# PSUM bank used for the layer-1 bias product in the start-up phase of a hand-synchronised GNN block

A Trainium2 kernel in raw Bass, reviewed for correctness before it was run.

## The reference

~~~python
import numpy as np
import jax
import jax.numpy as jnp
def _softmax(x, axis=-1):
    return jax.nn.softmax(x, axis=axis)
def _gelu(x):
    return jax.nn.gelu(x, approximate=True)
def _silu(x):
    return jax.nn.silu(x)
def _sigmoid(x):
    return jax.nn.sigmoid(x)
def _layernorm(x, axis=-1, eps=1e-05):
    m = jnp.mean(x, axis=axis, keepdims=True)
    v = jnp.var(x, axis=axis, keepdims=True)
    return (x - m) / jnp.sqrt(v + eps)
def _scatter_add(tgt, idx, src, axis=0):
    return tgt.at[idx].add(src)
def _segment_sum(src, seg, n):
    return jax.ops.segment_sum(src, seg, n)
kernel_name = 'mk_gnn_preln_d1_gnn_r8_10062d'
def setup_inputs(seed: int=0):
    np.random.seed(seed)
    _w = jnp.asarray
    def _rec_inputs():
        import jax
        import jax.numpy as jnp
        _gk = jax.random.key(seed)
        x = -0.0003713 + 1 * jax.random.normal(jax.random.fold_in(_gk, 1), (6250, 256), jnp.float32)
        _s = jax.random.randint(jax.random.fold_in(_gk, 2), (50000,), 0, 6250, jnp.int32)
        _d = jax.random.randint(jax.random.fold_in(_gk, 3), (50000,), 0, 6250, jnp.int32)
        _loop = jnp.arange(6250, dtype=jnp.int32)
        src = jnp.concatenate([_s, _d, _loop])
        dst = jnp.concatenate([_d, _s, _loop])
        _o = jnp.argsort(dst, stable=True)
        src = src[_o]
        dst = dst[_o]
        edge_attr_96 = -4.21973e-05 + 0.999841 * jax.random.normal(jax.random.fold_in(_gk, 12), (106250, 96), jnp.float32)
        return (x, src, dst, edge_attr_96)
    x, src, dst, edge_attr_96 = _rec_inputs()
    def _L0_gnn_setup():
        import jax, jax.numpy as jnp
        import numpy as np
        N_NODES = 6250
        N_EDGES = 100000
        EDGE_F = 96
        NODE_F = 256
        GLOB_F = 64
        HIDDEN = 1024
        N_GRAPHS = 8
        MLP_IN = NODE_F + 3 * EDGE_F + GLOB_F
        key = jax.random.key(seed)
        ks = jax.random.split(key, 9)
        x = jax.random.normal(ks[0], (N_NODES, NODE_F), dtype=jnp.float32)
        edge_attr = jax.random.normal(ks[1], (N_EDGES, EDGE_F), dtype=jnp.float32)
        u = jax.random.normal(ks[2], (N_GRAPHS, GLOB_F), dtype=jnp.float32)
        W1 = jax.random.normal(ks[3], (MLP_IN, HIDDEN), dtype=jnp.float32) * (1.0 / np.sqrt(MLP_IN))
        b1 = jax.random.normal(ks[4], (HIDDEN,), dtype=jnp.float32) * 0.01
        W2 = jax.random.normal(ks[5], (HIDDEN, NODE_F), dtype=jnp.float32) * (1.0 / np.sqrt(HIDDEN))
        b2 = jax.random.normal(ks[6], (NODE_F,), dtype=jnp.float32) * 0.01
        edge_index = jax.random.randint(ks[7], (2, N_EDGES), 0, N_NODES, dtype=jnp.int64 if jax.config.jax_enable_x64 else jnp.int32)
        batch = jnp.sort(jax.random.randint(ks[8], (N_NODES,), 0, N_GRAPHS, dtype=jnp.int32))
        return {'x': x, 'edge_attr': edge_attr, 'u': u, 'W1': W1, 'b1': b1, 'W2': W2, 'b2': b2, 'edge_index': edge_index, 'batch': batch}
    _L0_gnn_all = _L0_gnn_setup()
    _L0_gnn_in = {k: v for k, v in _L0_gnn_all.items() if k in ('u', 'W1', 'b1', 'W2', 'b2')}
    del _L0_gnn_all
    return {'x': x, 'src': src, 'dst': dst, 'edge_attr_96': edge_attr_96, 'L0_gnn_u': _L0_gnn_in['u'], 'L0_gnn_W1': _L0_gnn_in['W1'], 'L0_gnn_b1': _L0_gnn_in['b1'], 'L0_gnn_W2': _L0_gnn_in['W2'], 'L0_gnn_b2': _L0_gnn_in['b2']}
def reference(x, src, dst, edge_attr_96, L0_gnn_u, L0_gnn_W1, L0_gnn_b1, L0_gnn_W2, L0_gnn_b2):
    import jax
    import jax.numpy as jnp
    def _L0_gnn_ref(x, edge_attr, u, W1, b1, W2, b2, edge_index, batch):
        import jax, jax.numpy as jnp
        import numpy as np
        N_NODES = 6250
        N_EDGES = 100000
        EDGE_F = 96
        NODE_F = 256
        GLOB_F = 64
        HIDDEN = 1024
        N_GRAPHS = 8
        MLP_IN = NODE_F + 3 * EDGE_F + GLOB_F
        col = edge_index[1]
        n = x.shape[0]
        out1 = jax.ops.segment_sum(edge_attr, col, num_segments=n)
        cnt = jax.ops.segment_sum(jnp.ones((edge_attr.shape[0], 1), edge_attr.dtype), col, num_segments=n)
        out2 = jax.ops.segment_max(edge_attr, col, num_segments=n)
        out2 = jnp.where(cnt > 0, out2, jnp.zeros_like(out2))
        out3 = out1 / jnp.maximum(cnt, 1.0)
        h = jnp.concatenate([x, out1, out2, out3, u[batch]], axis=1)
        h = jax.nn.relu(h @ W1 + b1) @ W2 + b2
        return h + x
    edge_index = jnp.stack([src, dst])
    batch0 = jnp.zeros((6250,), jnp.int32)
    h = jnp.maximum(_layernorm(x, axis=-1), 0.0)
    x = x + _L0_gnn_ref(h, edge_attr_96, L0_gnn_u, L0_gnn_W1, L0_gnn_b1, L0_gnn_W2, L0_gnn_b2, edge_index, batch0)
    return x
_drawn_inputs = setup_inputs
def setup_inputs(seed=0):
    import zlib
    import numpy as np
    out = dict(_drawn_inputs(seed))
    spreads = {}
    factors = {'L0_gnn_b1': 8.0, 'L0_gnn_b2': 8.0}
    for name, (base, spread) in spreads.items():
        noise = np.random.default_rng([zlib.crc32(name.encode()), seed]).standard_normal(out[name].shape)
        drawn = base * np.exp(spread * noise) if base else spread * noise
        out[name] = jnp.asarray(drawn.astype(out[name].dtype))
    for name, factor in factors.items():
        out[name] = (out[name] * factor).astype(out[name].dtype)
    return out
~~~

## The kernel before

This version failed with a data race:

~~~text
PsumBankConflict: PSUM bank conflict (core 0): PE WRITE(l1ps1) and the earlier DVE READ(l1ps1) both use PSUM bank 1, partitions 0-31, and nothing orders them: the earlier instruction is DVE instruction #133 and engine PE is only synchronized with DVE instructions through #131. Two engines may not access one 2048-byte PSUM bank within the same 32-partition quadrant at the same time, reads included and whether or not their bytes overlap (here partitions 0-127 on DVE and 0-127 on PE): the bank is one single-ported RAM per partition and the hardware does not arbitrate. On trn2 the NEFF runs to completion and NRT reports TRAINIUM_NC_ERROR_TYPE_PSUM_COLLISION (NRT_EXEC_COMPLETED_WITH_ERR, code 1004), a colliding read can return corrupted data and a colliding Activation or DVE write is mostly dropped; measured for every pairing of a PE write, an Activation read or write and a DVE read or write in one block, clean across quadrants and across banks. Order the two with a semaphore wait, or put them on different banks. (neuron-cc's scheduler fences such pairs, in a pass concourse does not run; Tile serializes the accesses to each PSUM bank.)
Prior Instruction I-7094 : DVE TensorTensor wait:S[bias_ps]>=1 out=[dt.float32@b1e_set:[[8, 128], [1, 8]]] in=[dt.float32@l1ps1_set:[[512, 128], [1, 8]], dt.float32@b1c_set:[[8, 128], [1, 8]]] op=AluOpType.add  update:S[bias_set]++1
[cut]
~~~

Parts that the change does not touch are left out, as marked.

~~~python
import itertools
import concourse.bass as bass
from concourse import mybir
P = 128
def gnn_block(nc, x, dst, edge, u, W1, b1, W2, b2, out):
    f32, f32r, i32, bf16 = mybir.dt.float32, mybir.dt.float32r, mybir.dt.int32, mybir.dt.bfloat16
    ALU, ACT, AX = mybir.AluOpType, mybir.ActivationFunctionType, mybir.AxisListType
    N, D = x.shape
    NE, F = edge.shape
    G = u.shape[1]
    H = W1.shape[1]
    HC = H // P
    K = D + 3 * F
    assert K + G == W1.shape[0]
    KC = K // P
    KR = K - KC * P
    CAT = KC * P + 3 * KR
    FMAX = 3.3895e38
    EPS = 1e-5
    PER = -(-N // P)
    TWICE = PER * P - N
    LOW = [2, 2, 5, 5, 8, 8, 9, 9, 10, 10, 10, 10, 10, 10, 11, 11, 12, 12, 12, 12, 13, 13, 13, 13, 14, 14, 14, 14, 15, 15, 15, 15,
           15, 15, 15, 15, 16, 16, 16, 16, 17, 17, 17, 17, 18, 18, 18, 18, 20]
    CAP = [15, 15, 15, 15, 16, 16, 17, 17, 17, 17, 17, 17, 18, 18, 19, 19, 19, 19, 19, 19, 20, 20, 20, 20, 21, 21, 21, 21, 22, 22,
           22, 22, 23, 23, 24, 24, 24, 24, 25, 25, 27, 27, 28, 28, 29, 31, 32, 35, 40]
    assert len(LOW) == len(CAP) == PER
    BATCHES = [[(4, 5)], [(6, 7)], [(8, 9), (44,)], [(10, 11), (45,)], [(12, 13), (46,)], [(14, 15), (47,)], [(16, 17), (48,)],
               [(18, 19), (42, 43)], [(20, 21), (40, 41)], [(22, 23), (38, 39)], [(24, 25), (36, 37)], [(26, 27), (34, 35)],
               [(28, 29), (32, 33)], [(0, 1), (2, 3)], [(30, 31)]]
    NB = len(BATCHES)
    NCH = NB * HC
# ... lines 32 to 44 left out
    NG = len(groups)
    assert all(len(gs) <= 2 for gs in BATCHES)
    ELL, ES = 56, 26
    assert all(n * (k1 + k2) <= ELL and n * k2 <= ES for _, n, k1, k2, _, _ in groups)
    MASKED = 4
    assert all(k2 <= k1 or a < MASKED for a, _, k1, k2, _, _ in groups)
    KM = max(k2 for _, _, _, k2, _, _ in groups)
    XS = 4
    WARM = 26
# ... lines 54 to 58 left out
    SC = 850
    SR = NE // SC
    STEP = 50
    SPR = SC // STEP
    NS = NE // STEP
    assert SR * SC == NE and SR <= P and SPR * STEP == SC and NS * STEP == NE
    WIN = 21 * STEP
    MEAN = NE // N
# ... lines 67 to 70 left out
    ON_ACT = list(range(1, 45, 2))
    ON_DVE = [q for q in range(PER + 1) if q not in ON_ACT]
    ROW = 250
    NROW = NE // ROW
    assert NROW * ROW == NE
    def sbuf(name, shape, dt=f32):
        return nc.alloc_sbuf_tensor(name, shape, dt)
    w1h, w1l = sbuf("w1h", [P, KC, H], f32r), sbuf("w1l", [P, KC, H], f32r)
    w1r = sbuf("w1r", [3 * KR, H], f32r)
    w2h, w2l = sbuf("w2h", [P, HC, D], f32r), sbuf("w2l", [P, HC, D], f32r)
    b1e = sbuf("b1e", [P, HC])
    b2b = sbuf("b2b", [P, D])
    inh = [sbuf(f"inh{i}", [P, KC, 4 * P], f32r) for i in range(2)]
# ... lines 84 to 91 left out
    SLOT = (ELL + ES) * F
# ... lines 93 to 116 left out
    raw2 = xrf[:, 2 * 4 * D:4 * 4 * D].rearrange("p (c d) -> p c d", d=D)
    assert HC * D == 2 * 4 * D and H == 2 * 4 * P
    w1u = es[1][0:G, 0:H]
    u0, b1c = sbuf("u0", [G, 1]), sbuf("b1c", [P, HC])
    junkd, junka = ([catf[:, a + 304 * i:a + 304 * (i + 1)] for i in range(2)] for a in (1216, 1824))
    warm = sbuf("warm", [P, 2])
# ... lines 123 to 141 left out
    def psum(name, shape):
        return nc.alloc_psum_tensor(name, shape, f32)
    l1ps = [psum(f"l1ps{i}", [P, 4 * P]) for i in range(2)]
    yps = [psum(f"yps{i}", [P, 2 * D]) for i in range(4)]
    tps, tpr = psum("tps", [P, 4 * P]), psum("tpr", [P, 4 * P])
    S = nc.alloc_semaphore
# ... lines 148 to 151 left out
    thr_ready, act_counts, dve_counts = S("thr_ready"), S("act_counts"), S("dve_counts")
    w_hi, w_lo, w_pool, bias_ps, bias_set = S("w_hi"), S("w_lo"), S("w_pool"), S("bias_ps"), S("bias_set")
    e_step, warm_up = S("e_step"), S("warm_up")
    idx_ready, mask_ready, bad_ready, bad_ps, bad_step, flag_ready = (S(n) for n in
# ... lines 156 to 168 left out
    dstp = nc.dram_tensor("dstp", [NS + WIN // STEP, STEP], i32, kind="Internal").ap()
    gsum = nc.dram_tensor("gsum", [N, F], f32, kind="Internal").ap()
    gmax = nc.dram_tensor("gmax", [N, F], f32, kind="Internal").ap()
    gcnt = nc.dram_tensor("gcnt", [N, 1], f32, kind="Internal").ap()
    dst_row = dst.rearrange("(r c) -> r c", c=ROW)
    dst_sd = dst.rearrange("(r c) -> r c", c=SC)
    XUSES = [[b for b in range(NB) if b % XS == i] for i in range(XS)]
# ... lines 176 to 181 left out
    def ybank(b, j):
        return yps[b % 2 * 2 + j // 2]
    def ks(j):
        return slice(j * P, (j + 1) * P)
    EARLY = 8
    assert max(BATCHES[0][0] + BATCHES[1][0]) < EARLY and min(BATCHES[0][0] + BATCHES[1][0]) >= MASKED
    assert width(0) == width(1) == 2 and len(groups) > 2 and g_of[1] == [1]
    def trans_at(b, k):
        return HC - 1 if b == 1 else (2, 3, 5, 6)[k]
    def trans_bank(b, k):
        return yps[2 + b] if b < 2 and k == 1 else tps
    with nc.Block() as block:
        @block.sync
        def _(sp):
# ... lines 196 to 198 left out
            sp.dma_start(dstp[NS:NS + WIN // STEP, :], tail[:, :]).then_inc(dstp_in, 16)
            sp.dma_start(sd[0:SR - 1, SC:SC + 1], dst_sd[1:SR, 0:1], allow_slow_non_contiguous=True).then_inc(seam_in, 16)
            sp.wait_ge(win_in, 16)
            for c in range(0, KC, 2):
# ... lines 203 to 205 left out
            sp.dma_start(raw2, W2.rearrange("(c p) d -> p c d", p=P)).then_inc(w2_in, 16)
            sp.dma_start(w1u, W1[K:K + G, :]).then_inc(c_in, 16)
            sp.dma_start(u0[:, :], u[0:1, :].rearrange("a g -> g a"), allow_slow_non_contiguous=True).then_inc(c_in, 16)
            sp.dma_start(b1c[:, :], b1.rearrange("(c p) -> p c", p=P), allow_slow_non_contiguous=True).then_inc(c_in, 16)
            sp.dma_start(b2b[:, :], b2.rearrange("(a d) -> a d", a=1).broadcast_to([P, D])).then_inc(c_in, 16)
            sp.wait_ge(flag_ready, 1)
            general = sp.value_load(flag[0:1, 0:1], min_val=0, max_val=1)
            with sp.If(general > 0):
                for p, gout in enumerate((gsum, gmax)):
                    with sp.Fori(0, NROW) as r:
                        sp.wait_ge(g_used, r + (p * NROW + 1))
                        sp.dma_start(gdst, dst_row[bass.ds(r, 1), :]).then_inc(g_in, 16)
                        sp.dma_start(eT[0:F, :], edge[bass.ds(r * ROW, ROW), :].rearrange("e f -> f e"), allow_slow_non_contiguous=True).then_inc(g_in, 16)
                    sp.wait_ge(g_done, p + 1)
                    sp.dma_start(gout.rearrange("n f -> f n"), nodeT[0:F, :], allow_slow_non_contiguous=True).then_inc(g_out, 16)
                    if p == 0:
                        sp.dma_start(gcnt.rearrange("n a -> a n"), nodeT[F:F + 1, :], allow_slow_non_contiguous=True).then_inc(g_out, 16)
                    sp.wait_ge(g_out, 32 + p * 16)
        @block.gpsimd
        def _(pool):
            kw = dict(allow_small_or_imprecise_dtypes=True)
            pool.iota(brow[:, 0:P - 1], pattern=[[PER, P - 1]], base=0, channel_multiplier=0, **kw)
            pool.memset(brow[:, P - 1:P], float(N - PER))
# ... lines 229 to 321 left out
        def _(act):
# ... lines 323 to 342 left out
            def mask(g, piece=0, pieces=1):
                a, n, k1, k2, _, _ = groups[g]
                if g == 0:
                    act.wait_ge(mask_ready, 1)
                if g == 1 and piece == 0:
                    act.wait_ge(bias_ps, 1)
                if g == 2:
                    act.wait_ge(mask_ready, 2)
                if piece == 0:
                    act.wait_ge(ell_in[g % 2], ell_count(g))
                for at in range(n * k2 * piece // pieces, n * k2 * (piece + 1) // pieces):
                    j, e = at // k2, at % k2
                    src = (j * (k1 + k2) + k1 + e) * F
                    last = act.activation(es[g % 2][:, at * F:(at + 1) * F], ell[g % 2][:, src:src + F], ACT.Copy, scale=mk[:, a + j, e:e + 1])
                if piece == pieces - 1 or g == 0:
                    last.then_inc(masked, 1)
            def relu(C):
                cols = width(C // HC) * P
                m = C % HC
                act.wait_ge(l1_done, C + 1)
                act.wait_ge(lo_done, max(C - 1, 0))
                act.activation(hf[C % 2][:, 0:cols], l1ps[C % 2][:, 0:cols], ACT.Relu, bias=b1e[:, m:m + 1])
                act.wait_ge(l2_done, max(C - 2, 0))
                act.activation(hh[C % 3][:, 0:cols], l1ps[C % 2][:, 0:cols], ACT.Relu, bias=b1e[:, m:m + 1]).then_inc(hi_done, 1)
            def norm(b, k):
                old = before_in_slot(b, k)
                if k == 0:
                    act.wait_ge(ln_done, b + 1)
                    if b:
                        act.wait_ge(xb_done, b)
                if old is not None:
                    act.wait_ge(trans_done, old + 1)
                act.activation(cat[:, k, 0:D], xr[:, b % XS, k, :], ACT.Relu, bias=off[:, b % 2, k:k + 1], scale=rs[:, b % 2, k:k + 1]).then_inc(h_done, 1)
            def means(g):
                a, n, _, _, k, t = groups[g]
                act.wait_ge(tree_done, g + 1)
                for j in range(n):
                    c, sc = cat[:, k + j, :], rc[:, a + j:a + j + 1]
                    act.activation(c[:, D + 2 * F:KC * P], c[:, D:D + F - KR], ACT.Copy, scale=sc)
                    act.activation(c[:, KC * P:CAT].rearrange("p (r k) -> p r k", k=KR), c[:, None, D + F - KR:D + F].broadcast_to([P, 3, KR]),
                                   ACT.Copy, scale=sc).then_inc(outs_done, 1)
            def in_hi(b, k):
                act.wait_ge(trans_done, t_of[b][k] + 1)
                if k == 0 and b >= 2:
                    act.wait_ge(l1_done, (b - 1) * HC)
                act.activation(inh[b % 2][:, :, ks(k)], trans_bank(b, k)[:, :].rearrange("p (c n) -> p c n", n=P), ACT.Copy).then_inc(hiT_done, 1)
            def rem_in_hi(b):
                n = width(b)
                act.wait_ge(trans_done, t_of[b][-1] + 1)
                act.activation(inr[b % 2][:, 0:n * P], tpr[0:3 * KR, 0:n * P], ACT.Copy).then_inc(rem_hi, 1)
            def groups_in(b):
                return g_of[b] if b < NB else []
            def in_high(b, k):
                if b < NB and k < width(b):
                    in_hi(b, k)
                    if k == width(b) - 1:
                        rem_in_hi(b)
            mask(0, 0, 2)
            root(0)
            norm(0, 0)
            norm(0, 1)
            means(0)
            in_high(0, 0)
            in_high(0, 1)
            mask(1, 0, 2)
            act.wait_ge(bias_set, 1)
            relu(0)
            mask(1, 1, 2)
            relu(1)
            root(1)
            relu(2)
            relu(3)
            relu(4)
            norm(1, 0)
            norm(1, 1)
            relu(5)
            mask(2, 0, 2)
            means(1)
            relu(6)
            relu(7)
            in_high(1, 0)
            in_high(1, 1)
            mask(2, 1, 2)
            root(2)
            mask(3)
            for s in range(1, NB):
                b = s + 1
                n, gs, ahead = width(b) if b < NB else 0, groups_in(b), groups_in(b + 1)
                for m in range(HC):
                    if m == 1:
                        for k in range(min(n, 1)):
                            norm(b, k)
                    if m == 2:
                        for k in range(1, min(n, 2)):
                            norm(b, k)
                        if n:
                            means(gs[0])
                    if m == 3:
                        in_high(b, 0)
                        for k in range(2, n):
                            norm(b, k)
                    if m == 4:
                        in_high(b, 1)
                    if m == 5 and len(gs) > 1:
                        means(gs[1])
                    if m == 6:
                        in_high(b, 2)
                    if m == 7:
                        in_high(b, 3)
                    relu(s * HC + m)
                    if m == 0 and len(gs) > 1:
                        mask(gs[1], 1, 2)
                    if m == 6 and ahead:
                        root(b + 1)
                    if 4 <= m < 7 and ahead:
                        mask(ahead[0], m - 4, 3)
                    if m == 7 and len(ahead) > 1:
                        mask(ahead[1], 0, 2)
        @block.tensor
        def _(pe):
            pe.wait_ge(consts, 1)
            pe.wait_ge(coarse, 1)
            for r in range(SPR):
                last = pe.matmul(l1ps[0][:, 0:1], gcmp[:, r, :], ones_b[:, :], start=(r == 0), stop=(r == SPR - 1))
            last.then_inc(counted, 1)
            pe.wait_ge(c_in, 64)
            for m in range(HC):
                last = pe.matmul(l1ps[1][:, m:m + 1], w1u[:, ks(m)], u0[:, :], start=True, stop=True)
            last.then_inc(bias_ps, 1)
            pe.wait_ge(bad_ready, 1)
            pe.matmul(yps[3][0:1, 0:2], ones_f[:, :], bad[:, :], start=True, stop=True).then_inc(bad_ps, 1)
            def transposes(b, k):
                t = t_of[b][k]
                g = next(g for g in g_of[b] if groups[g][5] <= t < groups[g][5] + groups[g][1])
                pe.wait_ge(over_done, g + 1)
                pe.wait_ge(h_done, t + 1)
                pe.wait_ge(outs_done, t + 1)
                if t >= 2 or trans_bank(b, k) is tps and t:
                    pe.wait_ge(loT_done, t if trans_bank(b, k) is tps else t_of[b][0])
                for c in range(KC):
                    pe.transpose(trans_bank(b, k)[:, ks(c)], cat[:, k, ks(c)], ident[:, :])
                if k == 0 and b:
                    pe.wait_ge(rem_lo, b)
                pe.transpose(tpr[0:3 * KR, ks(k)], cat[:, k, KC * P:CAT], ident[:, :]).then_inc(trans_done, 1)
            def layer1(C):
                b, m = C // HC, C % HC
                cols = width(b) * P
                if m == 0:
                    pe.wait_ge(hiT_done, t_of[b][-1] + 1)
                if C >= 2:
                    pe.wait_ge(hi_done, C - 1)
                ps = l1ps[C % 2][:, 0:cols]
                for wt in (w1h, w1l):
                    if C == 0 and wt is w1l:
                        pe.wait_ge(w_pool, 2)
                    for c in range(KC):
                        if C == 0 and wt is w1l and c == 2:
                            pe.wait_ge(w_lo, 1)
                        pe.matmul(ps, wt[:, c, ks(m)], inh[b % 2][:, c, 0:cols], start=(c == 0 and wt is w1h), stop=False)
                if m == 0:
                    pe.wait_ge(loT_done, t_of[b][-1] + 1)
                for c in range(KC):
                    pe.matmul(ps, w1h[:, c, ks(m)], inl[b % 2][:, c, 0:cols], start=False, stop=False)
                if m == 0:
                    pe.wait_ge(rem_lo, b + 1)
                if C == 0:
                    pe.wait_ge(w_lo, 2)
                pe.matmul(ps, w1r[:, ks(m)], inr[b % 2][:, 0:cols], start=False, stop=True).then_inc(l1_done, 1)
            def layer2(C):
                b, m = C // HC, C % HC
                n = width(b)
                if m == 0:
                    if b >= 2:
                        pe.wait_ge(evac_done, evac_count(b - 2))
                pe.wait_ge(hi_done, C + 1)
                for j in range(n):
                    for wt in (w2h, w2l):
                        pe.matmul(ybank(b, j)[:, j % 2 * D:(j % 2 + 1) * D], hh[C % 3][:, ks(j)], wt[:, m, :],
                                  start=(m == 0 and j % 2 == 0 and wt is w2h), stop=False, skip_group_check=True)
                pe.wait_ge(lo_done, C + 1)
                for j in range(n):
                    last = pe.matmul(ybank(b, j)[:, j % 2 * D:(j % 2 + 1) * D], hl[C % 3][:, ks(j)], w2h[:, m, :],
                                     start=False, stop=(m == HC - 1), skip_group_check=True)
                last.then_inc(l2_done, 1)
            pe.wait_ge(w_pool, 1)
            pe.wait_ge(warm_up, 1)
            for _ in range(WARM):
                pe.matmul(yps[3][:, 0:2 * P], w1h[:, 0, 0:P], w1h[:, 1, 0:2 * P], start=True, stop=True)
            transposes(0, 0)
            transposes(0, 1)
            for C in range(NCH):
                s, m = C // HC, C % HC
                if C == 0:
                    pe.wait_ge(w_hi, 2)
                if C == 2:
                    pe.wait_ge(w_hi, 3)
                    pe.wait_ge(w_lo, 3)
                if C == HC:
                    layer2(C - 2)
                layer1(C)
                if C >= 2 and C != HC:
                    layer2(C - 2)
                for k in range(width(s + 1) if s + 1 < NB else 0):
                    if trans_at(s + 1, k) == m:
                        transposes(s + 1, k)
            for C in range(NCH - 2, NCH):
                layer2(C)
        @block.vector
        def _(dve):
            V = dve
            step = itertools.count(1)
            V.sem_inc(g_used, 1)
            dve.wait_ge(consts, 1)
            dve.wait_ge(sd_in, 16)
            V.tensor_tensor(out=gcmp, in0=brow[:, None, :].broadcast_to([SR, SPR, P]),
                            in1=sd[0:SR, 0:SC].rearrange("p (r c) -> p r c", c=STEP)[:, :, 0:1].broadcast_to([SR, SPR, P]), op=ALU.is_gt).then_inc(coarse, 1)
            dve.wait_ge(consts, 2)
            V.tensor_scalar(out=lim[:, :], in0=pid[:, :], scalar1=float(P - 1), scalar2=float(TWICE), op0=ALU.is_equal, op1=ALU.mult).then_inc(dve_step, 1)
            dve.wait_ge(dve_step, next(step))
            V.tensor_scalar(out=thr[:, :], in0=thr[:, :], scalar1=lim[:, 0:1], scalar2=None, op0=ALU.subtract).then_inc(dve_step, 1)
            dve.wait_ge(dve_step, next(step))
            V.tensor_scalar(out=thrh[:, :], in0=thr[:, :], scalar1=-0.5, scalar2=None, op0=ALU.add).then_inc(thr_ready, 1)
            V.tensor_scalar(out=ident[:, :], in0=wiota[:, :], scalar1=pid[:, 0:1], scalar2=None, op0=ALU.is_equal).then_inc(dve_step, 1)
            dve.wait_ge(dve_step, next(step))
            dve.wait_ge(counted, 1)
            V.tensor_scalar(out=rowi[:, :], in0=l1ps[0][:, 0:1], scalar1=-1.0, scalar2=0.0, op0=ALU.add, op1=ALU.max).then_inc(row_ready, 1)
            V.tensor_scalar(out=rowf[:, :], in0=l1ps[0][:, 0:1], scalar1=-1.0, scalar2=0.0, op0=ALU.add, op1=ALU.max).then_inc(dve_step, 1)
            dve.wait_ge(dve_step, next(step))
            V.tensor_scalar(out=wstart[:, :], in0=rowf[:, :], scalar1=float(STEP), scalar2=None, op0=ALU.mult)
            dve.wait_ge(consts, 3)
            V.tensor_scalar(out=lorow[:, :], in0=lorow[:, :], scalar1=0.0, scalar2=None, op0=ALU.max).then_inc(e_step, 1)
            V.tensor_tensor(out=t1[:, :], in0=lowrow[:, :], in1=caprow[:, :], op=ALU.subtract).then_inc(t1_step, 1)
            V.tensor_scalar(out=last1[:, :], in0=lowrow[:, :], scalar1=-1.0, scalar2=float(NE), op0=ALU.mult, op1=ALU.add)
            V.memset(badw[:, 1:4, :], 0.0)
            dve.wait_ge(t1_step, 1)
            dve.wait_ge(e_step, 1)
            V.scalar_tensor_tensor(out=lohalf[:, :], in0=wcrow[:, :], scalar=0.5, in1=lorow[:, :], op0=ALU.mult, op1=ALU.add).then_inc(e_step, 1)
            V.tensor_scalar(out=last2[:, :], in0=t1[:, :], scalar1=float(NE), scalar2=None, op0=ALU.add)
            dve.wait_ge(seam_in, 16)
            V.tensor_tensor(out=sbad[0:SR, :], in0=sd[0:SR, 0:SC], in1=sd[0:SR, 1:SC + 1], op=ALU.is_gt).then_inc(dve_step, 1)
            dve.wait_ge(dve_step, next(step))
            V.tensor_reduce(out=bad[0:SR, 1:2], in_=sbad[0:SR, :], axis=AX.X, op=ALU.max)
            dve.wait_ge(win_in, 16)
            for i, q in enumerate(ON_DVE):
                lo, w = part(q)
                dve.wait_ge(dve_counts, max(i - 1, 0))
                V.tensor_scalar(out=junkd[i % 2][:, 0:w], in0=dw[:, lo:lo + w], scalar1=thr[:, q:q + 1], scalar2=0.0, op0=ALU.is_lt, op1=ALU.add,
                                accum_out=cnt[:, q:q + 1]).then_inc(dve_counts, 1)
            dve.wait_ge(dve_counts, len(ON_DVE))
            dve.wait_ge(act_counts, len(ON_ACT))
            odd = slice(ON_ACT[0], ON_ACT[-1] + 1, 2)
            dve.wait_ge(e_step, 2)
            V.tensor_tensor(out=eloc[:, :], in0=cnt[:, :], in1=lorow[:, :], op=ALU.add).then_inc(e_step, 1)
# ... lines 596 to 660 left out
            dve.wait_ge(bad_ps, 1)
            V.tensor_copy(bad[0:1, :], yps[3][0:1, 0:2]).then_inc(dve_step, 1)
            dve.wait_ge(dve_step, next(step))
            V.tensor_tensor(out=bad[0:1, 0:1], in0=bad[0:1, 0:1], in1=bad[0:1, 1:2], op=ALU.add).then_inc(dve_step, 1)
# ... lines 665 to 712 left out
                                       in1=slots(buf, n, per, h, size), op=op)
            def tree_mid(g):
                a, n, k1, k2, _, _ = groups[g]
                halve(None, ell[g % 2], n, k1 + k2, k1 + k2, ALU.max)
                halve(None, es[g % 2], n, k2, k2, ALU.add).then_inc(dve_step, 1)
                dve.wait_ge(dve_step, next(step))
            def tree_tail(g):
                a, n, k1, k2, k, t = groups[g]
                b = next(c for c in range(NB) if g in g_of[c])
                mx, sm = k1 + k2 - (k1 + k2) // 2, k2 - k2 // 2
                old = [before_in_slot(b, k + j) for j in range(n)]
                while mx > 1 or sm > 1:
                    if mx == 2 or sm == 2:
                        for o in old:
                            if o is not None:
                                dve.wait_ge(trans_done, o + 1)
                    if sm > 1:
                        last = halve(cat[:, k:k + n, D:D + F] if sm == 2 else None, es[g % 2], n, k2, sm, ALU.add)
                        sm -= sm // 2
                    if mx > 1:
                        last = halve(cat[:, k:k + n, D + F:D + 2 * F] if mx == 2 else None, ell[g % 2], n, k1 + k2, mx, ALU.max)
                        mx -= mx // 2
                    if mx > 1 or sm > 1:
                        last.then_inc(dve_step, 1)
                        dve.wait_ge(dve_step, next(step))
                last.then_inc(tree_done, 1)
                with dve.If(general > 0):
                    dve.wait_ge(outs_done, t + n)
                    dve.wait_ge(gt_in, 48 * (t + n))
                    dve.wait_ge(tree_done, g + 1)
                    V.sem_inc(dve_turn, 1)
                    for j in range(n):
                        c, st = cat[:, k + j, :], gst[:, j, :]
                        V.tensor_copy(c[:, D:D + F], st[:, 0:F])
                        V.tensor_scalar(out=r2[:, 0, 0:1], in0=st[:, 2 * F:2 * F + 1], scalar1=1.0, scalar2=None, op0=ALU.min)
                        V.tensor_scalar(out=r2[:, 0, 1:2], in0=st[:, 2 * F:2 * F + 1], scalar1=1.0, scalar2=None, op0=ALU.max)
                        V.drain()
                        V.reciprocal(r2[:, 0, 2:3], r2[:, 0, 1:2])
                        V.drain()
                        V.tensor_scalar(out=c[:, D + F:D + 2 * F], in0=st[:, F:2 * F], scalar1=r2[:, 0, 0:1], scalar2=None, op0=ALU.mult)
                        V.tensor_scalar(out=c[:, D + 2 * F:KC * P], in0=st[:, 0:F - KR], scalar1=r2[:, 0, 2:3], scalar2=None, op0=ALU.mult)
                        V.tensor_scalar(out=c[:, KC * P:CAT].rearrange("p (r k) -> p r k", k=KR), in0=st[:, None, F - KR:F].broadcast_to([P, 3, KR]),
                                        scalar1=r2[:, 0, 2:3], scalar2=None, op0=ALU.mult)
                        V.drain()
                    V.sem_inc(gt_used, 1)
                V.sem_inc(over_done, 1)
            def moments(b):
                n = width(b)
                dve.wait_ge(x_in[b % XS], xs_count(b))
                for k in range(n):
                    last = V.bn_stats(out=stats[:, k, :], in_=xr[:, b % XS, k, :])
                last.then_inc(dve_step, 1)
                dve.wait_ge(dve_step, next(step))
                for k in range(n):
                    last = V.bn_aggr(out=mv[:, b % 2, k, :], in_=stats[:, k, :])
                last.then_inc(dve_step, 1)
                dve.wait_ge(dve_step, next(step))
                V.tensor_scalar(out=ve[:, b % 2, 0:n], in0=mv[:, b % 2, 0:n, 1], scalar1=EPS, scalar2=None, op0=ALU.add).then_inc(var_ready, 1)
            def scales(b):
                p, n = b % 2, width(b)
                dve.wait_ge(std_ready, b + 1)
                V.reciprocal(r0[:, p, 0:n], sd_[:, p, 0:n]).then_inc(dve_step, 1)
                dve.wait_ge(dve_step, next(step))
                V.tensor_tensor(out=r2[:, p, 0:n], in0=r0[:, p, 0:n], in1=r0[:, p, 0:n], op=ALU.mult).then_inc(dve_step, 1)
                dve.wait_ge(dve_step, next(step))
                V.tensor_tensor(out=r2[:, p, 0:n], in0=r2[:, p, 0:n], in1=ve[:, p, 0:n], op=ALU.mult).then_inc(dve_step, 1)
                dve.wait_ge(dve_step, next(step))
                V.tensor_scalar(out=r2[:, p, 0:n], in0=r2[:, p, 0:n], scalar1=-0.5, scalar2=1.5, op0=ALU.mult, op1=ALU.add).then_inc(dve_step, 1)
                dve.wait_ge(dve_step, next(step))
                V.tensor_tensor(out=rs[:, p, 0:n], in0=r0[:, p, 0:n], in1=r2[:, p, 0:n], op=ALU.mult).then_inc(dve_step, 1)
                dve.wait_ge(dve_step, next(step))
                V.scalar_tensor_tensor(out=off[:, p, 0:n], in0=mv[:, p, 0:n, 0], scalar=-1.0, in1=rs[:, p, 0:n], op0=ALU.mult, op1=ALU.mult).then_inc(ln_done, 1)
            def lo(C):
                cols = width(C // HC) * P
                dve.wait_ge(hi_done, C + 1)
                if C >= 3:
                    dve.wait_ge(l2_done, C - 2)
                V.tensor_tensor(out=hl[C % 3][:, 0:cols], in0=hf[C % 2][:, 0:cols], in1=hh[C % 3][:, 0:cols], op=ALU.subtract).then_inc(lo_done, 1)
            def in_lo(b, k):
                dve.wait_ge(hiT_done, t_of[b][k] + 1)
                V.tensor_tensor(out=inl[b % 2][:, :, ks(k)], in0=trans_bank(b, k)[:, :].rearrange("p (c n) -> p c n", n=P), in1=inh[b % 2][:, :, ks(k)], op=ALU.subtract).then_inc(loT_done, 1)
            def rem_in_lo(b):
                n = width(b)
                dve.wait_ge(rem_hi, b + 1)
                V.tensor_tensor(out=inr[b % 2][2 * KR:3 * KR, 0:n * P], in0=tpr[2 * KR:3 * KR, 0:n * P], in1=inr[b % 2][2 * KR:3 * KR, 0:n * P], op=ALU.subtract).then_inc(rem_lo, 1)
            def residual(b):
                n = width(b)
                dve.wait_ge(h_done, t_of[b][-1] + 1)
                for j in range(0, n, 2):
                    w = min(2, n - j)
                    last = V.tensor_tensor(out=xr[:, b % XS, j:j + w, :], in0=xr[:, b % XS, j:j + w, :], in1=cat[:, j:j + w, 0:D], op=ALU.add)
                last.then_inc(dve_step, 1)
                dve.wait_ge(dve_step, next(step))
                for j in range(0, n, 2):
                    w = min(2, n - j)
                    last = V.tensor_tensor(out=xr[:, b % XS, j:j + w, :], in0=xr[:, b % XS, j:j + w, :], in1=b2b[:, None, :].broadcast_to([P, w, D]), op=ALU.add)
                last.then_inc(xb_done, 1)
            def output(b):
                n = width(b)
                dve.wait_ge(l2_done, (b + 1) * HC)
                dve.wait_ge(xb_done, b + 1)
                for j in range(0, n, 2):
                    w = min(2, n - j)
                    V.tensor_tensor(out=xr[:, b % XS, j:j + w, :], in0=ybank(b, j)[:, 0:w * D].rearrange("p (j d) -> p j d", d=D),
                                    in1=xr[:, b % XS, j:j + w, :], op=ALU.add).then_inc(evac_done, 1)
            def in_low(b, k):
                if b < NB and k < width(b):
                    in_lo(b, k)
                    if k == width(b) - 1:
                        rem_in_lo(b)
            tree_head(0)
            V.sem_inc(warm_up, 1)
            moments(0)
            tree_mid(0)
            scales(0)
            tree_tail(0)
            dve.wait_ge(w_hi, 1)
            V.tensor_tensor(out=w1l[:, 2:4, :], in0=raw1[1], in1=w1h[:, 2:4, :], op=ALU.subtract).then_inc(w_lo, 1)
            in_low(0, 0)
            in_low(0, 1)
            dve.wait_ge(w_hi, 2)
            V.tensor_tensor(out=w1r[KR:2 * KR, :], in0=raw1r[KR:2 * KR, :], in1=w1r[KR:2 * KR, :], op=ALU.subtract).then_inc(w_lo, 1)
            dve.wait_ge(mb_step, 2)
            V.tensor_tensor(out=mk[:, 0:MASKED, :], in0=mk[:, 0:MASKED, :], in1=mb[:, :, :], op=ALU.mult).then_inc(mb_step, 1)
            dve.wait_ge(bias_ps, 1)
            V.tensor_tensor(out=b1e[:, :], in0=l1ps[1][:, 0:HC], in1=b1c[:, :], op=ALU.add).then_inc(bias_set, 1)
            dve.wait_ge(w_hi, 3)
            V.tensor_tensor(out=w2l[:, :, :], in0=raw2, in1=w2h[:, :, :], op=ALU.subtract).then_inc(w_lo, 1)
            overlap(late).then_inc(mask_ready, 1)
            moments(1)
            lo(0)
            tree_head(1)
            lo(1)
            tree_mid(1)
            lo(2)
            residual(0)
            scales(1)
            lo(3)
            tree_tail(1)
            lo(4)
            V.tensor_scalar(out=oidx[:, :], in0=ti_[:, :], scalar1=lim[:, 0:1], scalar2=8192.0, op0=ALU.is_lt, op1=ALU.mult).then_inc(dve_step, 1)
            dve.wait_ge(mb_step, 3)
            V.tensor_scalar(out=mb[:, :, :], in0=mk[:, 0:MASKED, :], scalar1=2.0, scalar2=-1.0, op0=ALU.mult, op1=ALU.add).then_inc(mb_step, 1)
            dve.wait_ge(dve_step, next(step))
            V.tensor_tensor(out=oidx[:, :], in0=oidx[:, :], in1=nid[:, :], op=ALU.add)
            dve.wait_ge(mb_step, 4)
            V.tensor_scalar(out=mb[:, :, :], in0=mb[:, :, :], scalar1=FMAX, scalar2=None, op0=ALU.mult)
            lo(5)
            lo(6)
            in_low(1, 0)
            in_low(1, 1)
            moments(2)
            residual(1)
            scales(2)
            tree_head(2)
            for s in range(1, NB + 1):
                b = s + 1
                n, gs = (width(b), g_of[b]) if b < NB else (0, [])
                for m in range(HC):
                    if s * HC + m - 1 < NCH:
                        lo(s * HC + m - 1)
                    if m == 0 and n:
                        tree_mid(gs[0])
                    if m == 1 and n:
                        tree_tail(gs[0])
                    if m == 2:
                        output(s - 1)
                        if len(gs) > 1:
                            tree_head(gs[1])
                    if m == 3:
                        in_low(b, 0)
                        if len(gs) > 1:
                            tree_mid(gs[1])
                    if m == 4:
                        in_low(b, 1)
                        if len(gs) > 1:
                            tree_tail(gs[1])
                    if m == 5 and s + 2 < NB:
                        moments(s + 2)
                    if m == 6:
                        in_low(b, 2)
                        if n:
                            residual(b)
                    if m == 7:
                        in_low(b, 3)
                        if s + 2 < NB:
                            scales(s + 2)
                            tree_head(g_of[s + 2][0])
_INS = ["x", "dst", "edge_attr_96", "L0_gnn_u", "L0_gnn_W1", "L0_gnn_b1", "L0_gnn_W2", "L0_gnn_b2"]
def kernel(**inputs):
    import numpy as _np
    import concourse.bacc as _bacc
    from concourse import mybir as _mybir
    from concourse.bass_utils import run_bass_kernel_spmd as _run
    nc = _bacc.Bacc("TRN2", target_bir_lowering=False, num_devices=1)
    arrays, args = {}, []
    for name in _INS:
        a = _np.ascontiguousarray(inputs[name])
        arrays[f"in_{name}"] = a
        args.append(nc.dram_tensor(f"in_{name}", a.shape, _mybir.dt.from_np(a.dtype), kind="ExternalInput").ap())
    shape = inputs["x"].shape
    args.append(nc.dram_tensor("out_y", shape, _mybir.dt.float32, kind="ExternalOutput").ap())
    gnn_block(nc, *args)
    r = _run(nc, [arrays], core_ids=[0])
    return r.results[0]["out_y"]
~~~

## The change

The constant part of the first layer's bias, W1's global rows times `u[0]`, is computed once by eight one-column matmuls and added to `b1` on the vector engine to give `b1e`. The change places that product in `yps[0]` instead of `l1ps[1]`. The tensor engine can then start the second hidden chunk in `l1ps[1]` without waiting for the vector engine to read the bias. `yps[0]` is not needed until the second layer's first chunk, which already depends on the activations that use `b1e`.

~~~diff
--- before.py
+++ after.py
@@ -466,9 +466,9 @@
                 last = pe.matmul(l1ps[0][:, 0:1], gcmp[:, r, :], ones_b[:, :], start=(r == 0), stop=(r == SPR - 1))
             last.then_inc(counted, 1)
             pe.wait_ge(c_in, 64)
             for m in range(HC):
-                last = pe.matmul(l1ps[1][:, m:m + 1], w1u[:, ks(m)], u0[:, :], start=True, stop=True)
+                last = pe.matmul(yps[0][:, m:m + 1], w1u[:, ks(m)], u0[:, :], start=True, stop=True)
             last.then_inc(bias_ps, 1)
             pe.wait_ge(bad_ready, 1)
             pe.matmul(yps[3][0:1, 0:2], ones_f[:, :], bad[:, :], start=True, stop=True).then_inc(bad_ps, 1)
             def transposes(b, k):
@@ -834,9 +834,9 @@
             V.tensor_tensor(out=w1r[KR:2 * KR, :], in0=raw1r[KR:2 * KR, :], in1=w1r[KR:2 * KR, :], op=ALU.subtract).then_inc(w_lo, 1)
             dve.wait_ge(mb_step, 2)
             V.tensor_tensor(out=mk[:, 0:MASKED, :], in0=mk[:, 0:MASKED, :], in1=mb[:, :, :], op=ALU.mult).then_inc(mb_step, 1)
             dve.wait_ge(bias_ps, 1)
-            V.tensor_tensor(out=b1e[:, :], in0=l1ps[1][:, 0:HC], in1=b1c[:, :], op=ALU.add).then_inc(bias_set, 1)
+            V.tensor_tensor(out=b1e[:, :], in0=yps[0][:, 0:HC], in1=b1c[:, :], op=ALU.add).then_inc(bias_set, 1)
             dve.wait_ge(w_hi, 3)
             V.tensor_tensor(out=w2l[:, :, :], in0=raw2, in1=w2h[:, :, :], op=ALU.subtract).then_inc(w_lo, 1)
             overlap(late).then_inc(mask_ready, 1)
             moments(1)
~~~

## The check

The check is the build for the chip, then a run in the instruction-level simulator with its race detector on. The run must end, and the outputs must be finite and agree with the reference within bounds. The ways it can end:

A. it passes
B. a data race: two accesses to the same memory (SBUF, PSUM or DRAM) that nothing orders, a PSUM bank conflict among them
C. a semaphore race: a wait that different increments can meet, or an increment or clear that is not ordered with a wait and can change what the wait sees
D. deadlock or hang: instructions wait on each other for ever, whether the build finds the cycle, the simulator stops, or the run times out
E. NaN or inf turns up in an output or on the way
F. wrong values: finite, but they differ from the reference by more than the check allows
G. a read of memory that was never written or still holds another tile's data, or an access out of bounds
H. the build refuses the kernel: no space, an operand or instruction that the hardware rules do not allow, or a check of the builder such as low-precision accumulation
I. the chip stops the program with an error

## The review, before the run

**The moved product, `yps[0]`.** PE writes columns 0 to 7, and `last.then_inc(bias_ps, 1)` publishes them. DVE reads them after `dve.wait_ge(bias_ps, 1)` and increments `bias_set`.

The next PE write to this bank is `layer2(0)`, because `ybank(0, 0)` and `ybank(0, 1)` are both `yps[0]`. The order is closed. ACT runs `act.wait_ge(bias_set, 1)` before `relu(0)`, `relu(0)` increments `hi_done`, and `layer2(0)` runs `pe.wait_ge(hi_done, C + 1)`.

No other PE write touches the bank earlier. The warm-up and the `bad` product use `yps[3]`. The early transposes use `tps`, `tpr`, `yps[2]` and `yps[3]`.

**Written bits.** Each bias column is a single matmul with `start=True`. The Trainium skill's PSUM page says such a start clears bits over the bank and not data, so the eight columns survive. `layer2(0)` starts the bank again for j=0, and j=1 overwrites on cleared bits. Safe.

**The old conflict.** `l1ps[1]` is now written only by `layer1` and read only by `relu`. `layer1(C)` waits `hi_done` at C-1, which covers `relu(C-2)`. Safe.

**Aliases.** `w1u` lies in `es[1]`. `mask(1, 0, 2)` waits `bias_ps` before overwriting it. Safe.

**Start-up progress.**
- `layer1(0)` needs `w_lo` 2, which DVE gives before the bias add. On PE, `w_lo` 3 is needed only at C == 2.
- `lo(0)` to `lo(6)`, `relu(0)` to `relu(7)` and the transposes at C == 7 were followed by count. No cycle was found.

**Transposes.** `tps` is reused only after `loT_done`, and `tpr` only after `rem_lo`. `yps[2]` is written again only after `loT_done` reaches 4. Safe.

**Hidden-chunk buffers.** `hf` has two slots guarded by `lo_done`. `hh` and `hl` have three slots guarded by `l2_done`. The counts agree.

**Least trusted: the `masked` count after the prologue.** The earlier failure stopped the run at `layer1(1)`, so nothing later has been tested.

`mask` increments when `piece == pieces - 1 or g == 0`, evidently once per group. The ACT prologue ends with `mask(3)`, which is piece 0 of 1. It does all of group 3 and increments.

The loop then begins with s=1 and b=2. `BATCHES[2]` is `[(8, 9), (44,)]`, so `gs` should be [2, 3]. At m == 0, `mask(gs[1], 1, 2)` therefore runs the second half of group 3 again and increments again. The steady state expects the first half only, as in `mask(ahead[1], 0, 2)`.

The counts are group 0: 1, group 1: 2, group 2: 3, group 3: 4, repeated half: 5, group 4: 6. The repeated write itself does no harm. `tree_head(3)` follows `lo(9)`, whose `hi_done` wait comes from `relu(9)`, after the repeat.

The extra increment matters for group 4. `tree_head` is not shown. If it waits `masked` at g+1, `tree_head(4)` is released at 5, before group 4 is masked.

Other waits do not cover the gap:
- On ACT at s=1, m == 6, the order is `relu(14)`, `root(3)`, `mask(4, 2, 3)`.
- On DVE at m == 7, `lo(14)` waits for `relu(14)` and `scales(3)` waits for `root(3)`. Both precede the last mask piece.
- `in_low(2, 3)` would give a later ACT wait, but `width(2)` is 3, so it emits nothing.

Group 4 has k2 = 17 - 10 = 7 and 14 slots, so slots 9 to 13 of `es[0]` would be written by ACT with no order against DVE's fold. That is an SBUF race. It is avoided only if the hidden wait allows for the extra increment.

**Shapes and numerics.** The operands of the two edited lines are otherwise unchanged: [128, 1] outputs, fp32 in PSUM, one PSUM input on DVE. Nothing here should alter values.

Chances: A 0.37, B 0.52, C 0.02, D 0.03, E 0.01, F 0.03, G 0.01, H 0.01, I 0.00

Forecast: B

## The result

The version failed with a data race.

~~~text
RaceCondition: Single-core race (core 0)
WRITE(work) without proper synchronization with prior op WRITE(work) which is Activation instruction #108, but this WRITE is only synchronized with Activation instructions through #94.
Prior Instruction I-1672 : ACT Activation out=[dt.float32@work_set+13728:[[15744, 128], [1, 96]]] in=[dt.float32@work_set+10080:[[15744, 128], [1, 96]], 0, dt.float32@mk_set+885:[[980, 128], [1, 1]], 0] func=ActivationFunctionType.Copy 
Current Instruction I-1683 : ACT Activation out=[dt.float32@work_set+13728:[[15744, 128], [1, 96]]] in=[dt.float32@work_set+10080:[[15744, 128], [1, 96]], 0, dt.float32@mk_set+885:[[980, 128], [1, 1]], 0] func=ActivationFunctionType.Copy 
~~~

## The repair

A later version passed the same check. Against the failing version:

~~~diff
--- before.py
+++ after.py
@@ -418,19 +418,19 @@
             relu(5)
             mask(2, 0, 2)
             means(1)
             relu(6)
             relu(7)
             in_high(1, 0)
             in_high(1, 1)
             mask(2, 1, 2)
             root(2)
-            mask(3)
+            mask(3, 0, 2)
             for s in range(1, NB):
                 b = s + 1
                 n, gs, ahead = width(b) if b < NB else 0, groups_in(b), groups_in(b + 1)
                 for m in range(HC):
                     if m == 1:
                         for k in range(min(n, 1)):
                             norm(b, k)
                     if m == 2:
                         for k in range(1, min(n, 2)):
~~~

## Why

**The fault.** Group 3 is masked one and a half times. The ACT prologue ends with `mask(3)`, whose defaults are `piece=0, pieces=1`, so it covers every slot of the group. The steady loop starts at s=1 with b=2. There `gs` is [2, 3], because `BATCHES[2]` is `[(8, 9), (44,)]`. At m == 0, after `relu(8)`, it runs `mask(gs[1], 1, 2)`, which writes the second half of group 3 again. In the steady state the first half comes from `mask(ahead[1], 0, 2)`, so the prologue does not match the loop.

**The addresses confirm it.**
- `SLOT` is (56 + 26) * 96 = 7872, and two slots make the 15744 in the message.
- `es[1]` would start at 7872 + 56 * 96 = 13248. The output offset 13728 is 480 further, or slot 5.
- The input offset 10080 - 7872 is 2208, or 23 * 96. That is k1 + e = 18 + 5, and `LOW[44]` is 18.
- `mk_set+885` with a row of 980 = 49 * 20 is 44 * 20 + 5.

This is column 44, e = 5. `CAP[44]` is 29, so k2 is 11, and `range(11 // 2, 11)` begins at 5. The current instruction is the first write of the repeated half.

**The numbers fit.** After slot 5, `mask(3)` writes five more slots. `relu(8)` then has three waits and two activations. If each wait takes a number, I-1672 + 5 + 5 + 1 gives I-1683.

**Why nothing orders the pair.** The only waits between the two writes are those of `relu(8)`.
- `l1_done` at 9 comes from `layer1(8)`, whose latest link back to ACT is `rem_lo` at 2, and through it `rem_in_hi(1)`.
- `lo_done` at 7 leads to `relu(6)`.
- `l2_done` at 6 leads to `relu(5)`.

After `rem_in_hi(1)`, ACT issues seven activations of `mask(2, 1, 2)`, then `root(2)`, then slots 0 to 5 of `mask(3)`. If `root(2)` is one instruction, that makes 14, exactly #94 to #108. The checker did not take ACT's program order as an order between these two writes.

**The repair.** `mask(3, 0, 2)` writes slots 0 to 4 and does not increment `masked`. The loop's `mask(3, 1, 2)` writes slots 5 to 10 and gives the single increment. Each slot is written once, so this is a cure and not a silenced check. It also removes the extra `masked` increment. It is the only changed line in the later version, which passed.

**Not involved.** The move of the bias product to `yps[0]` has no part in this race. It removed the earlier PSUM conflict. The mask lines are not in that change. The earlier run stopped at a PE write of `l1ps1`, at `layer1(1)`, whereas the repeated mask follows `relu(8)`, which waits for `layer1(8)`.

**Not settled.** `tree_head` is left out, so nothing shows whether the extra increment would also have released DVE too early for group 4.

## On a chip

The repeated write itself would probably do no harm: by the code, both writes store the same product of the same `ell` slot and the same `mk` column, and the Trainium skill's page "PSUM — Partial Sum Buffer" gives ScalarE's queue as strict FIFO. The extra `masked` increment could let the vector engine fold a group before it is fully masked, but that depends on a wait in lines left out. No run on a chip is shown.

## The review in hindsight

The letter was right, and so was the place: the review named `mask(3)` in the prologue, the repeated `mask(gs[1], 1, 2)` at s=1, and the extra increment. The pair of accesses was wrong. It passed over the actual race with "The repeated write itself does no harm." That sentence checked only that DVE's `tree_head(3)` follows the repeat. It assumed that two ACT writes to the same bytes need no order.

The code hints otherwise. In the counting loop, `dve.wait_ge(dve_counts, max(i - 1, 0))` stands before each reuse of `junkd`, where the only earlier access shown is DVE's own write two trips back. Following the three waits of `relu(8)` back to ACT would have ended at `rem_in_hi(1)`, before `mask(3)`, and shown without any hidden line that no wait orders the two writes.

Instead the forecast rested on group 4 in `es[0]` and on a `tree_head` wait that is left out. That condition is stated in the review, and it is the likely reason why 0.37 stayed on a pass.

## What to carry to other kernels

When a prologue hands over to a steady loop, list for each group which pieces the prologue does and which pieces the loop does; together they must cover every slot once and give the increments that the waits count on. Two ScalarE writes of the same bytes need an ordering wait or an explicit drain to satisfy the race detector, even when the values are equal; the warm-up matmuls here, which rewrite `yps[3]` with no wait between them, were not reported. After a fix moves a run past its first failure, review the whole stretch behind it, since the earlier stop had hidden it.
